# Division of the weight low-part subtractions between Pool and the Vector engine during setup

A Trainium2 kernel in raw Bass, reviewed for correctness before it was run.

## The reference

~~~python
import numpy as np
import jax
import jax.numpy as jnp
def _softmax(x, axis=-1):
    return jax.nn.softmax(x, axis=axis)
def _gelu(x):
    return jax.nn.gelu(x, approximate=True)
def _silu(x):
    return jax.nn.silu(x)
def _sigmoid(x):
    return jax.nn.sigmoid(x)
def _layernorm(x, axis=-1, eps=1e-05):
    m = jnp.mean(x, axis=axis, keepdims=True)
    v = jnp.var(x, axis=axis, keepdims=True)
    return (x - m) / jnp.sqrt(v + eps)
def _scatter_add(tgt, idx, src, axis=0):
    return tgt.at[idx].add(src)
def _segment_sum(src, seg, n):
    return jax.ops.segment_sum(src, seg, n)
kernel_name = 'mk_cond_resid_d2_seqx_r4_8445fe'
def setup_inputs(seed: int=0):
    np.random.seed(seed)
    _w = jnp.asarray
    def _rec_inputs():
        import jax
        import jax.numpy as jnp
        _rk = jax.random.key(seed)
        x = -0.000125 + 0.9999 * jax.random.normal(jax.random.fold_in(_rk, 1), (8, 256, 1024), jnp.float32)
        _lenS = 256 - jax.random.randint(jax.random.fold_in(_rk, 7), (8,), 0, max(1, 256 // 4) + 1, jnp.int32)
        _lenS2 = 256 - jax.random.randint(jax.random.fold_in(_rk, 8), (8,), 0, max(1, 256 // 4) + 1, jnp.int32)
        itok_B_0_23 = jax.random.randint(jax.random.fold_in(_rk, 11), (8,), 0, 24, jnp.int32)
        itok_B_0_7 = jax.random.randint(jax.random.fold_in(_rk, 12), (8,), 0, 8, jnp.int32)
        return (x, itok_B_0_23, itok_B_0_7)
    x, itok_B_0_23, itok_B_0_7 = _rec_inputs()
    def _L0_cond_setup():
        import jax, jax.numpy as jnp
        import numpy as np
        R = 16
        ALPHA = 32
        SCALING = ALPHA / R
        SLOTS = 32
        IN_F = 1024
        OUT_F = 1024
        B, T = (8, 256)
        key = jax.random.key(seed)
        k1, k2, k3, k4, k5, k6 = jax.random.split(key, 6)
        x = jax.random.normal(k1, (B, T, IN_F), dtype=jnp.float32)
        adapter_mapping = jax.random.randint(k2, (B,), 0, SLOTS, dtype=jnp.int32)
        W = jax.random.normal(k3, (OUT_F, IN_F), dtype=jnp.float32) * 0.02
        b = jax.random.normal(k4, (OUT_F,), dtype=jnp.float32) * 0.02
        lora_As = jax.random.normal(k5, (SLOTS, IN_F, R), dtype=jnp.float32) * 0.02
        lora_Bs = jax.random.normal(k6, (SLOTS, R, OUT_F), dtype=jnp.float32) * 0.02
        return {'x': x, 'adapter_mapping': adapter_mapping, 'W': W, 'b': b, 'lora_As': lora_As, 'lora_Bs': lora_Bs}
    _L0_cond_all = _L0_cond_setup()
    _L0_cond_in = {k: v for k, v in _L0_cond_all.items() if k in ('W', 'b', 'lora_As', 'lora_Bs')}
    del _L0_cond_all
    def _L1_cond_setup():
        import jax, jax.numpy as jnp
        import numpy as np
        TOP_K = 2
        LANG_BIAS = 5.0
        SCALING = 32.0 / 16.0
        LANGUAGE_PAD_ID = -1
        key = jax.random.key(seed)
        ks = jax.random.split(key, 6)
        B, T, D, O, E, R = (4, 512, 1024, 1024, 8, 16)
        x = jax.random.normal(ks[0], (B, T, D), dtype=jnp.float32)
        language_ids = jax.random.randint(ks[1], (B,), 0, E).astype(jnp.int64)
        W = jax.random.normal(ks[2], (O, D), dtype=jnp.float32) * (1.0 / np.sqrt(D))
        Wr = jax.random.normal(ks[3], (E, D), dtype=jnp.float32) * (1.0 / np.sqrt(D))
        A = jax.random.normal(ks[4], (E, R, D), dtype=jnp.float32) * (1.0 / np.sqrt(D))
        Bm = jax.random.normal(ks[5], (O, R), dtype=jnp.float32) * 0.0
        Bm = jnp.broadcast_to(Bm, (E, O, R)) + jax.random.normal(ks[5], (E, O, R), dtype=jnp.float32) * 0.02
        return {'x': x, 'language_ids': language_ids, 'W': W, 'Wr': Wr, 'A': A, 'B': Bm}
    _L1_cond_all = _L1_cond_setup()
    _L1_cond_in = {k: v for k, v in _L1_cond_all.items() if k in ('W', 'Wr', 'A', 'B')}
    del _L1_cond_all
    return {'x': x, 'itok_B_0_23': itok_B_0_23, 'itok_B_0_7': itok_B_0_7, 'L0_cond_W': _L0_cond_in['W'], 'L0_cond_b': _L0_cond_in['b'], 'L0_cond_lora_As': _L0_cond_in['lora_As'], 'L0_cond_lora_Bs': _L0_cond_in['lora_Bs'], 'L1_cond_W': _L1_cond_in['W'], 'L1_cond_Wr': _L1_cond_in['Wr'], 'L1_cond_A': _L1_cond_in['A'], 'L1_cond_B': _L1_cond_in['B']}
def reference(x, itok_B_0_23, itok_B_0_7, L0_cond_W, L0_cond_b, L0_cond_lora_As, L0_cond_lora_Bs, L1_cond_W, L1_cond_Wr, L1_cond_A, L1_cond_B):
    import jax
    import jax.numpy as jnp
    def _L0_cond_ref(x, adapter_mapping, W, b, lora_As, lora_Bs):
        import jax, jax.numpy as jnp
        import numpy as np
        R = 16
        ALPHA = 32
        SCALING = ALPHA / R
        SLOTS = 32
        IN_F = 1024
        OUT_F = 1024
        B, T = (8, 256)
        base_out = jnp.einsum('bti,oi->bto', x, W) + b
        A = lora_As[adapter_mapping]
        Bm = lora_Bs[adapter_mapping]
        lora_h = jnp.einsum('bti,bir->btr', x, A)
        lora_out = jnp.einsum('btr,bro->bto', lora_h, Bm)
        return base_out + lora_out * SCALING
    def _L1_cond_ref(x, language_ids, W, Wr, A, B):
        import jax, jax.numpy as jnp
        import numpy as np
        TOP_K = 2
        LANG_BIAS = 5.0
        SCALING = 32.0 / 16.0
        LANGUAGE_PAD_ID = -1
        base = jnp.einsum('btd,od->bto', x, W)
        E = Wr.shape[0]
        logits = jnp.einsum('btd,ed->bte', x.astype(jnp.float32), Wr.astype(jnp.float32))
        expert_targets = language_ids
        valid = expert_targets >= 0
        tgt = jnp.where(valid, expert_targets, 0)
        bias = jax.nn.one_hot(tgt, E, dtype=logits.dtype) * LANG_BIAS
        bias = jnp.where(valid[:, None], bias, 0.0)
        logits = logits + bias[:, None, :]
        topw, topi = jax.lax.top_k(logits, TOP_K)
        weights = jax.nn.softmax(topw, axis=-1)
        gates = jnp.sum(jax.nn.one_hot(topi, E, dtype=weights.dtype) * weights[..., None], axis=-2)
        gates = gates.astype(x.dtype)
        h = jnp.einsum('btd,erd->bter', x, A)
        lora_out = jnp.einsum('bter,bte,eor->bto', h, gates, B)
        return base + SCALING * lora_out
    x = x + _L0_cond_ref(x, itok_B_0_23, L0_cond_W, L0_cond_b, L0_cond_lora_As, L0_cond_lora_Bs)
    x = x + _L1_cond_ref(x, itok_B_0_7, L1_cond_W, L1_cond_Wr, L1_cond_A, L1_cond_B)
    return x
_drawn_inputs = setup_inputs
def setup_inputs(seed=0):
    import zlib
    import numpy as np
    out = dict(_drawn_inputs(seed))
    spreads = {}
    factors = {'L0_cond_b': 4.211, 'L1_cond_Wr': 3.636}
    for name, (base, spread) in spreads.items():
        noise = np.random.default_rng([zlib.crc32(name.encode()), seed]).standard_normal(out[name].shape)
        drawn = base * np.exp(spread * noise) if base else spread * noise
        out[name] = jnp.asarray(drawn.astype(out[name].dtype))
    for name, factor in factors.items():
        out[name] = (out[name] * factor).astype(out[name].dtype)
    return out
~~~

## The kernel before

This version passed the check below.

Parts that the change does not touch are left out, as marked.

~~~python
from contextlib import ExitStack
import concourse.bass as bass
from concourse import mybir
F32 = mybir.dt.float32
F32R = mybir.dt.float32r
I32 = mybir.dt.int32
U32 = mybir.dt.uint32
ALU = mybir.AluOpType
ACT = mybir.ActivationFunctionType
P = 128
BANK = 512
LANG_BIAS = 5.0
SCALING = 32.0 / 16.0
def build(nc, x, adapter_ids, language_ids, w0, bias0, lora_a0, lora_b0, w1, w_router, lora_a1, lora_b1, out):
    BATCH, SEQ, D = x.shape
    SLOTS, _, R0 = lora_a0.shape
    E, R1, _ = lora_a1.shape
    O = w0.shape[0]
    TILES = BATCH * SEQ // P
    KT = D // P
    OT = O // P
    PER_BANK = BANK // P
    ER = E * R1
    AR = ER + E
    PIECES = 3
    PIECE = (O + 2 * R0) // PIECES
    PIECE1 = 4 * (-(-(O + AR) // (4 * PIECES)))
    assert SEQ == 2 * P and O == D and ER == P and KT == 2 * PER_BANK and 4 * R0 == 64 and PIECES * PIECE == O + 2 * R0
    assert D == 4 * KT * 32 and PIECE % 32 == 0 and (PIECES - 1) * PIECE1 < O and PIECE1 <= BANK
    x_rows = x.rearrange("b t d -> (b t) d")
    out_rows = out.rearrange("b t d -> (b t) d")
    a1_rows = lora_a1.rearrange("e r d -> (e r) d")
    x1_scratch = nc.dram_tensor("x1_scratch", (P, D), F32, kind="Internal").ap()
    ctx = ExitStack()
    with ctx:
        def sb(name, shape, dt=F32):
            return ctx.enter_context(nc.sbuf_tensor(name, shape, dt))
        def pb(name, shape):
            return ctx.enter_context(nc.psum_tensor(name, shape, F32))
        def sem(name):
            return ctx.enter_context(nc.semaphore(name))
        w0_hi, w0_lo = sb("w0_hi", [P, KT, O + 2 * R0], F32R), sb("w0_lo", [P, KT, O], F32R)
        a0 = w0_hi[:, :, O:O + 2 * R0]
        w1_hi, w1_lo = sb("w1_hi", [P, KT, O + AR], F32R), sb("w1_lo", [P, KT, O + AR], F32R)
        b1_hi, b1_lo = sb("b1_hi", [P, O], F32R), sb("b1_lo", [P, O], F32R)
        a0_raw = sb("a0_raw", [P, KT, R0])
        b0_raw = sb("b0_raw", [P, O])
        b0 = sb("b0", [P, O], F32R)
        x_blocks, x_turned_blocks = sb("x_blocks", [P, D]), sb("x_turned_blocks", [P, D])
        xT_hi, xT_lo = sb("xT_hi", [P, KT, P], F32R), sb("xT_lo", [P, KT, P], F32R)
        x1_turned_rows, x1_turned_blocks = sb("x1_turned_rows", [P, D]), sb("x1_turned_blocks", [P, D])
        x1T_hi, x1T_lo = sb("x1T_hi", [P, KT, P], F32R), sb("x1T_lo", [P, KT, P], F32R)
        outs = sb("outs", [P, 2, O])
        stage = sb("stage", [P, 2, D])
        h_part = sb("h_part", [P, R0])
        h_nat = sb("h_nat", [P, R0])
        h_stack = sb("h_stack", [P, 4, 32])
        hT = sb("hT", [P, P], F32R)
        h1_nat = sb("h1_nat", [P, ER])
        logits = sb("logits", [P, E])
        top = sb("top", [P, 8])
        top_index = sb("top_index", [P, 8], U32)
        top_index_f = sb("top_index_f", [P, 2])
        top_gap = sb("top_gap", [P, 1])
        top_exp = sb("top_exp", [P, 1])
        exp_sum = sb("exp_sum", [P, 1])
        exp_inv = sb("exp_inv", [P, 1])
        top_gate = sb("top_gate", [P, 2])
        gate_each = sb("gate_each", [P, 2, E])
        gates = sb("gates", [P, E])
        gated = sb("gated", [P, ER])
        gT_hi, gT_lo = sb("gT_hi", [P, P], F32R), sb("gT_lo", [P, P], F32R)
        ident = sb("ident", [P, P])
        one = sb("one", [P, 1])
        experts = sb("experts", [P, E])
        languages = sb("languages", [P, BATCH], I32)
        languages_f = sb("languages_f", [P, BATCH])
        language_bias = sb("language_bias", [P, BATCH, E])
        adapters = sb("adapters", [1, BATCH], I32)
        acc0 = pb("acc0", [P, PIECES, BANK])
        h_sum = acc0[:, PIECES - 1, O - (PIECES - 1) * PIECE:PIECE]
        acc1 = pb("acc1", [P, PIECES, BANK])
        ar_sum = acc1[:, PIECES - 1, O - (PIECES - 1) * PIECE1:O - (PIECES - 1) * PIECE1 + AR]
        h_bank = pb("h_bank", [P, BANK])
        g_bank = pb("g_bank", [P, BANK])
        ids_in = sem("ids_in")
        languages_in = sem("languages_in")
        bias_in = sem("bias_in")
        x_in = sem("x_in")
        x1_stored, x1_in = sem("x1_stored"), sem("x1_in")
        a0_in, b0_in = sem("a0_in"), sem("b0_in")
        pair_in = [sem("pair_in_stage"), sem("pair_in_outs")]
        single_in = [sem(f"single_in{s}") for s in range(3)]
        out_stored = [sem("out_stored_even"), sem("out_stored_odd")]
        ident_made, consts_made, b0_cleared = sem("ident_made"), sem("consts_made"), sem("b0_cleared")
        pool_step = sem("pool_step")
        one_added, w_lo_by_pool, b1_lo_done = sem("one_added"), sem("w_lo_by_pool"), sem("b1_lo_done")
        a0_split, b0_split = sem("a0_split"), sem("b0_split")
        b1_turned = sem("b1_turned")
        x0_used, x1_used = sem("x0_used"), sem("x1_used")
        h_summed, h_turned, y0_summed = sem("h_summed"), sem("h_turned"), sem("y0_summed")
        ar_summed, g_turned, y1_summed = sem("ar_summed"), sem("g_turned"), sem("y1_summed")
        w_hi_done = sem("w_hi_done")
        b1_ordered, b1_out, b1_hi_done = sem("b1_ordered"), sem("b1_out"), sem("b1_hi_done")
        x_hi_done, x1_hi_done = sem("x_hi_done"), sem("x1_hi_done")
        h_part_done, hT_done, b0_hi_done = sem("h_part_done"), sem("hT_done"), sem("b0_hi_done")
        exp_done, g_hi_done, out_done = sem("exp_done"), sem("g_hi_done"), sem("out_done")
        w_turned, x_turned, x1_turned = sem("w_turned"), sem("x_turned"), sem("x1_turned")
        w_lo_by_dve = sem("w_lo_by_dve")
        x_lo_done, x1_lo_done = sem("x_lo_done"), sem("x1_lo_done")
        h_stacked, gap_done, gated_done, g_lo_done = sem("h_stacked"), sem("gap_done"), sem("gated_done"), sem("g_lo_done")
        setup_step, h_step, gate_step = sem("setup_step"), sem("h_step"), sem("gate_step")
        loads = ([("w0", t) for t in (6, 7, 5, 4, 3, 2, 1, 0)] + [("a1", 0)] + [("w1", t) for t in range(OT - 2, OT)]
                 + [("router", 0)] + [("w1", t) for t in range(OT - 2)])
        B1_LOAD = len(loads)
        def parts_of_x(i):
            return (x1T_hi, x1T_lo) if isinstance(i, int) and i == 0 else (xT_hi, xT_lo)
        def parts_of_x1(i):
            return (xT_hi, xT_lo) if isinstance(i, int) and i == TILES - 1 else (x1T_hi, x1T_lo)
        singles = [stage[:, 0, :], stage[:, 1, :], x_blocks[:, :]]
        x1_buffers = [x1_turned_rows[:, :], x1_turned_blocks[:, :]]
        B1_PLACE = B1_LOAD - 2
        def place(u):
            return B1_PLACE if u == B1_LOAD else u if u < B1_PLACE else u + 1
        def single_slot(u):
            return u if u < 2 else (place(u) - OT) % 3
        def raw_slot(u):
            if 2 <= u < OT:
                return (stage, outs)[u // 2 % 2][:, 1 - u % 2, :]
            return singles[single_slot(u)]
        def turned_slot(u):
            return x1_buffers[u % 2] if u < OT else outs[:, u % 2, :]
        def wait_raw_free(engine, u):
            if u < OT:
                if u >= 4:
                    engine.wait_ge(w_turned, u - 2)
            elif u == OT + 2:
                engine.wait_ge(x_turned, 2)
            else:
                engine.wait_ge(w_turned, OT - 2 if u < OT + 2 else place(u) - 2)
        def wait_raw(engine, u):
            if u < 2:
                engine.wait_ge(single_in[single_slot(u)], 64)
            elif u < OT:
                engine.wait_ge(pair_in[u // 2 % 2], 64 * (u // 4 + (u // 2 % 2)))
            else:
                before = (place(u) - OT) // 3 + (1 if single_slot(u) < 2 else 0)
                engine.wait_ge(single_in[single_slot(u)], 64 * before + (16 if u == B1_LOAD else 64))
        def wait_turned_free(engine, u):
            if OT <= u < OT + 2:
                engine.wait_ge(w_turned, OT)
            elif u >= 2:
                wait_split(engine, u - 1)
        def gets_one(u):
            return loads[u][0] in ("w0", "w1")
        def additions(u):
            return len([v for v in range(u + 1) if gets_one(v)])
        def loaded_through(names):
            return 1 + max(u for u, load in enumerate(loads) if load in names)
        pool_lows = (4, 6, 9, 14, 16)
        def wait_split(engine, count):
            by_pool = len([u for u in range(count) if u in pool_lows])
            if count > by_pool:
                engine.wait_ge(w_lo_by_dve, count - by_pool)
            if by_pool:
                engine.wait_ge(w_lo_by_pool, by_pool)
        H0_AT, H1_AT, X1L_AT = OT - 3, OT + 4, OT + 6
        LATE = (3, OT - 2, OT, OT + 7)
        assert H0_AT < OT <= H1_AT < X1L_AT < B1_LOAD
        b1_staged, b1_rows = raw_slot(B1_LOAD), b0_raw[:, :]
        def in_place(blocks, ks=slice(0, KT)):
            return blocks.rearrange("p (b k j) -> p b k j", b=4, k=KT)[:, :, ks, :]
        def chunks(target, ks=slice(0, KT)):
            return target[:, ks, :].rearrange("p k (b j) -> p b k j", b=4)
        def weight_target(u, w):
            kind, t = loads[u]
            turned = turned_slot(u)
            if kind == "router":
                return w[1][:, :, O + ER:O + AR], turned[:, 0:KT * 32].rearrange("p (k j) -> p k j", k=KT)[:, :, 0:E]
            start = {"w0": t * P, "w1": t * P, "a1": O}[kind]
            return chunks(w[kind != "w0"][:, :, start:start + P]), in_place(turned)
        def b1_target(b1):
            return b1[:, :].rearrange("q (p j) -> q j p", j=OT)
        def b1_bank(g):
            return (h_bank, g_bank)[g][:, :].rearrange("p (k n) -> p k n", k=PER_BANK)
        def b1_blocks(g=None):
            blocks = b0_raw[:, :].rearrange("q (j p) -> q j p", j=OT)
            return blocks if g is None else blocks[:, g * PER_BANK:(g + 1) * PER_BANK, :]
        LAST_PIECES = [(piece, slice(piece * PIECE1, min((piece + 1) * PIECE1, O))) for piece in (PIECES - 1, 0, 1)]
        block = ctx.enter_context(nc.Block())
        @block.sync
        def _(sp):
            def load_blocks(dst, src, arrived):
                for a in range(4):
                    sp.dma_start(dst[32 * a:32 * a + 32, :].rearrange("j (b n) -> j b n", b=4),
                                 src[:, D // 4 * a:D // 4 * (a + 1)].rearrange("(b j) n -> j b n", b=4)
                                 ).then_inc(arrived, 16)
            def load_weights(u):
                wait_raw_free(sp, u)
                slot = raw_slot(u)
                arrived = single_in[single_slot(u)]
                if u == B1_LOAD:
                    sp.dma_start(slot.rearrange("p (e n) -> p e n", e=E),
                                 lora_b1.rearrange("e (p j) r -> p e (j r)", p=P)).then_inc(arrived, 16)
                    return
                kind, t = loads[u]
                if kind == "router":
                    for a in range(4):
                        sp.dma_start(slot[32 * a:32 * a + E, 0:D // 4], w_router[:, D // 4 * a:D // 4 * (a + 1)]
                                     ).then_inc(arrived, 16)
                else:
                    rows = {"w0": w0, "w1": w1, "a1": a1_rows}[kind]
                    load_blocks(slot, rows[t * P:(t + 1) * P, :], arrived)
            def load_pair(u):
                wait_raw_free(sp, u)
                t = loads[u + 1][1]
                pair = (stage, outs)[u // 2 % 2]
                for a in range(4):
                    sp.dma_start(pair[32 * a:32 * a + 32, :, :].rearrange("j s (b n) -> j (s b) n", b=4),
                                 w0[t * P:(t + 2) * P, D // 4 * a:D // 4 * (a + 1)].rearrange(
                                     "(b j) n -> j b n", b=8)).then_inc(pair_in[u // 2 % 2], 16)
            def load_x(i):
                load_blocks(x_blocks[:, :], x_rows[bass.ds(i * P, P), :], x_in)
            def store_x1(i):
                sp.wait_ge(x1_turned, 2 * i + 2)
                sp.dma_start(x1_scratch, x1_turned_rows[:, :]).then_inc(x1_stored, 16)
            def place_x1(i):
                sp.wait_ge(x1_stored, 16 * (i + 1))
                load_blocks(x1_turned_blocks[:, :], x1_scratch, x1_in)
            def slot_id(b):
                return sp.value_load(adapters[0:1, bass.ds(b, 1)], min_val=0, max_val=SLOTS - 1)
            def load_a0(s):
                for a in range(4):
                    sp.dma_start(a0_raw[32 * a:32 * a + 32, :, :],
                                 lora_a0[bass.ds(s, 1), D // 4 * a:D // 4 * (a + 1), :].rearrange(
                                     "s (k c) r -> c (s k) r", k=KT)).then_inc(a0_in, 16)
            def load_b0(s):
                for row in (0, R0, 64, 64 + R0):
                    sp.dma_start(b0_raw[row:row + R0, :],
                                 lora_b0[bass.ds(s, 1), :, :].rearrange("s r o -> (s r) o")).then_inc(b0_in, 16)
            def store_out(i, slot):
                sp.wait_ge(out_done, 2 * (i + 1))
                sp.dma_start(out_rows[bass.ds(i * P, P), :], outs[:, slot, :]).then_inc(out_stored[slot], 16)
            sp.dma_start(adapters[0:1, :], adapter_ids.rearrange("(a b) -> a b", a=1)).then_inc(ids_in, 16)
            load_x(0)
            for u in range(2):
                load_weights(u)
            sp.wait_ge(ids_in, 16)
            first_id = slot_id(0)
            load_pair(2)
            load_a0(first_id)
            load_pair(4)
            load_pair(6)
            sp.wait_ge(b0_cleared, 1)
            load_b0(first_id)
            for row in (32, 96):
                sp.dma_start(b0_raw[row:row + 1, :], bias0.rearrange("(a b) -> a b", a=1)).then_inc(bias_in, 16)
            sp.dma_start(languages[:, :], language_ids.rearrange("(a b) -> a b", a=1).to_broadcast([P, BATCH])
                         ).then_inc(languages_in, 16)
            sp.wait_ge(x_turned, 1)
            load_x(1)
            for u in range(OT, OT + 5):
                load_weights(u)
            store_x1(0)
            for u in range(OT + 5, OT + 7):
                load_weights(u)
            wait_split(sp, OT)
            place_x1(0)
            for u in range(OT + 7, B1_PLACE):
                load_weights(u)
            load_weights(B1_LOAD)
            for u in range(B1_PLACE, B1_LOAD):
                load_weights(u)
            sp.wait_ge(b1_ordered, 1)
            for slot in range(2):
                sp.sem_inc(out_stored[slot], 16)
            with sp.Fori(1, TILES // 2) as n:
                s = slot_id(n)
                for slot in range(2):
                    i = 2 * n + slot
                    sp.wait_ge(x_turned, i)
                    load_x(i)
                    if slot == 0:
                        sp.wait_ge(a0_split, n)
                        load_a0(s)
                        sp.wait_ge(b1_lo_done, 1)
                        sp.wait_ge(b0_split, n)
                        load_b0(s)
                    store_x1(i - 1)
                    place_x1(i - 1)
                    store_out(i - 2, slot)
            store_x1(TILES - 1)
            place_x1(TILES - 1)
            store_out(TILES - 2, 0)
            for k, (_, cols) in enumerate(LAST_PIECES):
                sp.wait_ge(out_done, 2 * (TILES - 1) + k + 1)
                sp.dma_start(out_rows[(TILES - 1) * P:TILES * P, cols], outs[:, 1, cols]).then_inc(out_stored[1], 16)
            sp.wait_ge(out_stored[0], 16 * (TILES // 2 + 1))
            sp.wait_ge(out_stored[1], 16 * (TILES // 2 + len(LAST_PIECES)))
        @block.gpsimd
        def _(pool):
            steps = [0]
            def link(ins):
                steps[0] += 1
                ins.then_inc(pool_step, 1)
                pool.wait_ge(pool_step, steps[0])
            link(nc.gpsimd.memset(ident[:, :], 0.0))
            nc.gpsimd.affine_select(out=ident[:, :], in_=ident[:, :], compare_op=ALU.not_equal, fill=1.0, base=0,
                                    pattern=[[-1, P]], channel_multiplier=1).then_inc(ident_made, 1)
            pool.wait_ge(ident_made, 1)
            nc.gpsimd.memset(b0_raw[:, :], 0.0).then_inc(b0_cleared, 1)
            pool.wait_ge(b0_cleared, 1)
            link(nc.gpsimd.memset(one[:, :], 1.0))
            link(nc.gpsimd.memset(h_stack[:, :, :], 0.0))
            link(nc.gpsimd.memset(h_stack[:, 1:4:2, 0:1], 1.0))
            nc.gpsimd.iota(experts[:, :], pattern=[[1, E]], base=0, channel_multiplier=0,
                           allow_small_or_imprecise_dtypes=True).then_inc(consts_made, 1)
            pool.wait_ge(consts_made, 1)
            def split_a0(b, done):
                pool.wait_ge(a0_in, 64 * (b + 1))
                nc.gpsimd.tensor_tensor(out=a0[:, :, 0:R0], in0=a0_raw[:, :, :],
                                        in1=one[:, :].rearrange("p (a b) -> p a b", a=1).to_broadcast([P, KT, R0]),
                                        op=ALU.mult).then_inc(pool_step, 1)
                pool.wait_ge(pool_step, done)
                nc.gpsimd.tensor_tensor(out=a0[:, :, R0:2 * R0], in0=a0_raw[:, :, :],
                                        in1=a0[:, :, 0:R0].bitcast(F32), op=ALU.subtract).then_inc(a0_split, 1)
                pool.wait_ge(a0_split, b + 1)
            def split_b0(b, done):
                pool.wait_ge(b0_in, 64 * (b + 1))
                for k, first in enumerate((0, 64)):
                    nc.gpsimd.tensor_tensor(out=b0[first:first + 32, :], in0=b0_raw[first:first + 32, :],
                                            in1=one[first:first + 32, :].to_broadcast([32, O]),
                                            op=ALU.mult).then_inc(pool_step, 1)
                    pool.wait_ge(pool_step, done + k)
                nc.gpsimd.tensor_tensor(out=b0[64:96, :], in0=b0_raw[64:96, :],
                                        in1=b0[64:96, :].bitcast(F32), op=ALU.subtract).then_inc(b0_split, 1)
                pool.wait_ge(b0_split, b + 1)
            def x_low(i):
                for bank in range(2):
                    ks = slice(bank * PER_BANK, (bank + 1) * PER_BANK)
                    pool.wait_ge(x_hi_done, 2 * i + bank + 1)
                    nc.gpsimd.tensor_tensor(out=chunks(xT_lo, ks), in0=in_place(x_turned_blocks[:, :], ks),
                                            in1=chunks(xT_hi, ks).bitcast(F32), op=ALU.subtract).then_inc(x_lo_done, 1)
                    pool.wait_ge(x_lo_done, 2 * i + bank + 1)
            def add_one(u):
                t = loads[u][1]
                wait_raw(pool, u)
                group = slice(32 * (t // 2), 32 * (t // 2) + 32)
                first = raw_slot(u)[group, 128 * (t % 2):128 * (t % 2) + 32]
                diagonal = bass.AP(tensor=first.tensor, offset=first.offset,
                                   ap=[list(first.ap[0]), [D // 4 + 32, 4], [1, 32]])
                ones = ident[group, group].rearrange("p (a n) -> p a n", a=1).to_broadcast([32, 4, 32])
                nc.gpsimd.tensor_tensor(out=diagonal, in0=diagonal, in1=ones, op=ALU.add).then_inc(one_added, 1)
                pool.wait_ge(one_added, additions(u))
            def low_weights(u):
                pool.wait_ge(w_hi_done, u + 1)
                lo, src = weight_target(u, (w0_lo, w1_lo))
                hi, _ = weight_target(u, (w0_hi, w1_hi))
                nc.gpsimd.tensor_tensor(out=lo, in0=src, in1=hi.bitcast(F32), op=ALU.subtract).then_inc(w_lo_by_pool, 1)
                pool.wait_ge(w_lo_by_pool, len([v for v in pool_lows if v <= u]))
            add_one(0)
            add_one(1)
# ... lines 363 to 376 left out
            for u in range(OT + 2, B1_LOAD):
                if gets_one(u):
                    add_one(u)
                if u - 1 in pool_lows:
                    low_weights(u - 1)
            pool.wait_ge(b1_hi_done, 1)
# ... lines 383 to 611 left out
        def _(dve):
# ... lines 613 to 621 left out
            def low_weights(u):
                if u in pool_lows:
                    return
                dve.wait_ge(w_hi_done, u + 1)
# ... lines 626 to 670 left out
            GATE_STEPS = 12
# ... lines 672 to 765 left out
_INS = ["x", "itok_B_0_23", "itok_B_0_7", "L0_cond_W", "L0_cond_b", "L0_cond_lora_As", "L0_cond_lora_Bs",
        "L1_cond_W", "L1_cond_Wr", "L1_cond_A", "L1_cond_B"]
def kernel(**inputs):
# ... lines 769 to 774 left out
    for name in _INS:
        a = _np.ascontiguousarray(inputs[name])
        arrays[f"in_{name}"] = a
        args.append(nc.dram_tensor(f"in_{name}", a.shape, _mybir.dt.from_np(a.dtype), kind="ExternalInput").ap())
    shape = inputs["x"].shape
    args.append(nc.dram_tensor("out_y", shape, _mybir.dt.float32, kind="ExternalOutput").ap())
# ... lines 781 to 784 left out
~~~

## The change

Each of the 18 weight loads is turned, rounded to a float32r high part, and then given a low part by subtracting that high part from the turned data. The tuple `pool_lows` names the loads whose subtraction runs on Pool; the Vector engine does the others. The change moves loads 12 and 17 to Pool and gives 16 back to the Vector engine, so that Pool takes six of the eighteen. `wait_split` derives its thresholds for both engines from the same tuple.

~~~diff
--- before.py
+++ after.py
@@ -156,9 +156,9 @@
         def additions(u):
             return len([v for v in range(u + 1) if gets_one(v)])
         def loaded_through(names):
             return 1 + max(u for u, load in enumerate(loads) if load in names)
-        pool_lows = (4, 6, 9, 14, 16)
+        pool_lows = (4, 6, 9, 12, 14, 17)
         def wait_split(engine, count):
             by_pool = len([u for u in range(count) if u in pool_lows])
             if count > by_pool:
                 engine.wait_ge(w_lo_by_dve, count - by_pool)
~~~

## The check

The check is the build for the chip, then a run in the instruction-level simulator with its race detector on. The run must end, and the outputs must be finite and agree with the reference within bounds. The ways it can end:

A. it passes
B. a data race: two accesses to the same memory (SBUF, PSUM or DRAM) that nothing orders, a PSUM bank conflict among them
C. a semaphore race: a wait that different increments can meet, or an increment or clear that is not ordered with a wait and can change what the wait sees
D. deadlock or hang: instructions wait on each other for ever, whether the build finds the cycle, the simulator stops, or the run times out
E. NaN or inf turns up in an output or on the way
F. wrong values: finite, but they differ from the reference by more than the check allows
G. a read of memory that was never written or still holds another tile's data, or an access out of bounds
H. the build refuses the kernel: no space, an operand or instruction that the hardware rules do not allow, or a check of the builder such as low-precision accumulation
I. the chip stops the program with an error

## The review, before the run

**Load numbers.** `loads` holds eight w0 tiles (u = 0..7), a1 (8), w1 tiles 6 and 7 (9, 10), the router (11) and w1 tiles 0..5 (12..17). So `B1_LOAD` is 18 and `OT` is 8. Load 17 is w1 tile 5, the last weight load.

**Vector side.** `if u in pool_lows: return` now skips 4, 6, 9, 12, 14 and 17. The engine still does 0, 1, 2, 3, 5, 7, 8, 10, 11, 13, 15 and 16, which is twelve. `wait_split(engine, 18)` asks `w_lo_by_dve` for 18 - 6 = 12. These agree.

**Pool side: the least trusted place.** Membership in the tuple does not issue the work. Pool issues it in `for u in range(OT + 2, B1_LOAD):` with `if u - 1 in pool_lows: low_weights(u - 1)`. There u runs 10..17, so u - 1 runs 9..16.
- u = 10 issues load 9.
- u = 13 issues load 12.
- u = 15 issues load 14.
- Load 17 would need u = 18, which the range excludes.

The old tuple ended at 16, exactly the last index this loop can reach. After the loop comes `pool.wait_ge(b1_hi_done, 1)`, with no visible call for 17. Hidden Pool code is unchanged. In the old version load 17 belonged to the Vector engine, so an unconditional Pool call for it there would have made both engines write the same `w1_lo` data with nothing that orders them. Only a hidden conditional tail call could rescue this version.

**Consequence.** Pool increments `w_lo_by_pool` for 4 and 6 (in the omitted early part) and for 9, 12 and 14. That is five. Any `wait_split(engine, 18)` asks `w_lo_by_pool` for `by_pool` = 6.

The consumers of the complete w1 need that count. The layer-1 product reads `w1_lo` for tile 5, and `loaded_through` over the w1 names returns 18. Reuse of `outs[:, 1, :]`, the turned slot of load 17, also needs the subtraction to be over. PE or an output writer therefore stops on a sixth increment that never comes. `out_done` and `x1_turned` then stop, and SP stalls in `store_out` or the tile loop. The Trainium skill's page "Debugging Trainium Hangs" lists an unsatisfiable semaphore wait first among hang causes.

Without such a wait, `w1_lo` for tile 5 would be read unwritten. The old version needed that ordering under the race detector, so the wait should exist and the hang comes first.

**Checked and found safe.**
- Pool's own waits: `len([v for v in pool_lows if v <= u])` gives 3, 4 and 5 for loads 9, 12 and 14, matching the increments in order.
- Load 12 on Pool makes no cycle. `add_one(13)` needs raw 13, which needs `w_turned` >= 11. `low_weights(12)` needs `w_hi_done` >= 13. Neither depends on load 13 or 14 being split.
- Turned-slot reuse: u = 14 waits `wait_split(13)`, that is nine Vector and four Pool increments, and so covers load 12. u = 16 needs 10 and 5; u = 17 needs 11 and 5. All are reachable.
- Load 16 returns to the Vector engine through its general path, and its increment is counted there.
- Raw buffers: `wait_raw_free` and `wait_raw` follow `w_turned` and load order, and do not use the tuple.
- PSUM: neither variant of the subtraction touches it; source and targets are in SBUF.
- Numerics and shapes: both engines appear to compute the same subtraction for `weight_target`, so moving a load changes no value. Pool's form already served loads 9, 14 and 16, which are also w1 tiles.

**Chances.** A 7%, B 1%, C 1%, D 86%, E 1%, F 1%, G 2%, H 1%, I 0%.

Forecast: D.

## The result

The version deadlocked.

~~~text
DeadlockException: Deadlock detected!
simulate(): machine quiescent with 45 timeline(s) still parked — deadlock:
  core 0 I-1320: parked on SemWait { wait: SyncWait { sync_type: semaphore, id: 131, ant_name: Some("g_turned"), wait_mode: sem_ge_reg, wait_value: None, wait_reg: Some("Activation_tmp_1315") }, receive_overhead_ns: 8 }
  core 0 I-1322: parked on DeviceAcquire { device: Engine { engine: Activation, component: WAIT_STAGE }, role: OTHER, parts: DeviceParts { mask: 65535, mode: 0 } }
  core 0 I-1324: parked on DeviceAcquire { device: Engine { engine: Activation, component: WAIT_STAGE }, role: OTHER, parts: DeviceParts { mask: 65535, mode: 0 } }
  core 0 I-1617: parked on SemWait { wait: SyncWait { sync_type: semaphore, id: 143, ant_name: Some("g_hi_done"), wait_mode: sem_ge_reg, wait_value: None, wait_reg: Some("DVE_tmp_1549") }, receive_overhead_ns: 7 }
  core 0 I-1619: parked on DeviceAcquire { device: Engine { engine: DVE, component: WAIT_STAGE }, role: OTHER, parts: DeviceParts { mask: 65535, mode: 0 } }
  core 0 I-1621: parked on DeviceAcquire { device: Engine { engine: DVE, component: WAIT_STAGE }, role: OTHER, parts: DeviceParts { mask: 65535, mode: 0 } }
  core 0 I-1813: parked on SemWait { wait: SyncWait { sync_type: semaphore, id: 144, ant_name: Some("out_done"), wait_mode: sem_ge_reg, wait_value: None, wait_reg: Some("SP_tmp_258") }, receive_overhead_ns: 0 }
  core 0 I-492: parked on SemWait { wait: SyncWait { sync_type: semaphore, id: 137, ant_name: Some("x_hi_done"), wait_mode: sem_ge_reg, wait_value: None, wait_reg: Some("Pool_tmp_489") }, receive_overhead_ns: 35 }
  core 0 I-495: parked on DeviceAcquire { device: Engine { engine: Pool, component: WAIT_STAGE }, role: OTHER, parts: DeviceParts { mask: 65535, mode: 0 } }
  core 0 I-737: parked on DeviceAcquire { device: Engine { engine: PE, component: WAIT_STAGE }, role: OTHER, parts: DeviceParts { mask: 65535, mode: 0 } }
  core 0 I-737: parked on SemWait { wait: SyncWait { sync_type: semaphore, id: 120, ant_name: Some("w_lo_by_pool"), wait_mode: sem_ge_imm, wait_value: Some(6), wait_reg: None }, receive_overhead_ns: 29 }
  core 0 I-738: parked on DeviceAcquire { device: Engine { engine: PE, component: WAIT_STAGE }, role: OTHER, parts: DeviceParts { mask: 65535, mode: 0 } }
  core 0 I-739: parked on DeviceAcquire { device: Engine { engine: PE, component: WAIT_STAGE }, role: OTHER, parts: DeviceParts { mask: 65535, mode: 0 } }
  core 0 I-740: parked on DeviceAcquire { device: Engine { engine: PE, component: WAIT_STAGE }, role: OTHER, parts: DeviceParts { mask: 65535, mode: 0 } }
[cut]
~~~

## The repair

A later version passed the same check. Against the failing version:

~~~diff
--- before.py
+++ after.py
@@ -151,19 +151,19 @@
                 engine.wait_ge(w_turned, OT)
             elif u >= 2:
                 wait_split(engine, u - 1)
         def gets_one(u):
             return loads[u][0] in ("w0", "w1")
         def additions(u):
             return len([v for v in range(u + 1) if gets_one(v)])
         def loaded_through(names):
             return 1 + max(u for u, load in enumerate(loads) if load in names)
-        pool_lows = (4, 6, 9, 12, 14, 17)
+        pool_lows = (4, 6, 12, 14, 16)
         def wait_split(engine, count):
             by_pool = len([u for u in range(count) if u in pool_lows])
             if count > by_pool:
                 engine.wait_ge(w_lo_by_dve, count - by_pool)
             if by_pool:
                 engine.wait_ge(w_lo_by_pool, by_pool)
         H0_AT, H1_AT, X1L_AT = OT - 3, OT + 4, OT + 6
         LATE = (3, OT - 2, OT, OT + 7)
         assert H0_AT < OT <= H1_AT < X1L_AT < B1_LOAD
~~~

## Why

**The fault.** The tuple `pool_lows = (4, 6, 9, 12, 14, 17)` is read in two ways, and for load 17 they disagree.

The first reading is the threshold. `wait_split(engine, count)` counts the members below `count`. A count of 18 covers every weight load and gives `by_pool` = 6, so the caller waits for `w_lo_by_pool` to reach 6. The Vector engine's `if u in pool_lows: return` skips load 17.

The second reading issues the work. Pool's late loop is `for u in range(OT + 2, B1_LOAD):` with `if u - 1 in pool_lows: low_weights(u - 1)`. Here `OT` is 8, and `loads` has 8 + 1 + 2 + 1 + 6 = 18 entries, so `B1_LOAD` is 18. The index u runs 10..17 and u - 1 runs 9..16. The loop issues loads 9, 12 and 14, and 17 lies one past its reach. Loads 4 and 6 come from earlier code that is left out; they were in the tuple of the version that passed. Pool makes five increments in all.

**How the message comes about.** On Pool, the late loop comes first and `pool.wait_ge(b1_hi_done, 1)` follows it. Pool is parked on `x_hi_done` with a register value. The printed setup code computes its wait values as Python integers, so Pool is in a runtime loop, past its setup. No printed line ahead of it raises `w_lo_by_pool` again.

PE is the waiter. I-737 is parked on `w_lo_by_pool` with `wait_value: Some(6)`. The tuple gives 6 only when the count includes load 17, so this is the wait for all 18 loads. It is not a cycle at its root: no printed line makes the sixth increment, and it had not come when the machine stopped.

The other engines then stop. Activation waits on `g_turned`, the Vector engine on `g_hi_done`, and SP on `out_done`, which in its loop is the wait in `store_out`. The lines that raise these semaphores are left out. Their names suit a chain behind PE, but the printed code does not prove each link.

**The repair.** The tuple becomes (4, 6, 12, 14, 16). Taking 17 out removes the wait that could not be met. The Vector engine no longer skips load 17, and every member above 6 lies in 9..16. The late loop issues 12 at u = 13, 14 at u = 15 and 16 at u = 17. With loads 4 and 6 that makes five increments against a threshold of 5. The Vector engine owes 18 - 5 = 13. The missing subtraction is now done, so this is a cure and not a silenced check.

Moving 9 to the Vector engine and 16 to Pool is not needed for the count. By the same arithmetic (4, 6, 9, 12, 14) would balance, or the loop could be followed by a call for load 17. Both are not run.

**Not settled.** The evidence does not show why 9 and 16 were exchanged, nor the PE line that issues I-737. The message list is cut.

## On a chip

The chip would hang as well: PE would wait for a sixth increment that no instruction makes, and the run would end in a timeout. This rests on the code's count and on the Trainium skill's page "Debugging Trainium Hangs", which names unsatisfiable semaphore waits as a cause of hangs; no chip run is shown.

## The review in hindsight

The review named the fault and the letter. The deciding step was "Membership in the tuple does not issue the work", followed by writing out that u - 1 runs 9..16 while the tuple held 17. It then compared five increments with a threshold of 6, and the tool printed that 6.

It also dealt with the left-out Pool lines by reasoning: in the version that passed, an unconditional call for load 17 would have made both engines write the same `w1_lo` data with nothing that orders them, so only a conditional tail call could help. The run shows that none did.

One statement named more than the result shows: "`out_done` and `x1_turned` then stop". In SP's loop `store_x1(i - 1)` and `place_x1(i - 1)` come before `store_out(i - 2, slot)`. SP was parked on `out_done`, so it had already passed the `x1_turned` wait of that trip. This does not touch the forecast.

## What to carry to other kernels

When a table of indices decides both which engine does a piece of work and how many increments others wait for, check each entry against the range of the loop that issues the work. A look-behind loop that handles `u - 1` does not itself handle the last value of u; look for the call that does. Count the increments the issuing code really makes and compare them with the threshold derived from the table, most of all when an edit adds the first or last index.
